# Rescheduling of the top-MLP layers and the pair moves inside the chunk loop, with extra TensorE matmuls before the tail

A Trainium2 kernel in raw Bass, reviewed for correctness before it was run.

## The reference

~~~python
import numpy as np
import jax
import jax.numpy as jnp
def _softmax(x, axis=-1):
    return jax.nn.softmax(x, axis=axis)
def _gelu(x):
    return jax.nn.gelu(x, approximate=True)
def _silu(x):
    return jax.nn.silu(x)
def _sigmoid(x):
    return jax.nn.sigmoid(x)
def _layernorm(x, axis=-1, eps=1e-05):
    m = jnp.mean(x, axis=axis, keepdims=True)
    v = jnp.var(x, axis=axis, keepdims=True)
    return (x - m) / jnp.sqrt(v + eps)
def _scatter_add(tgt, idx, src, axis=0):
    return tgt.at[idx].add(src)
def _segment_sum(src, seg, n):
    return jax.ops.segment_sum(src, seg, n)
kernel_name = 'mk_dlrm_tower_d1_rec_r8_d7e81d'
def setup_inputs(seed: int=0):
    np.random.seed(seed)
    _w = jnp.asarray
    def _rec_inputs():
        import jax
        import jax.numpy as jnp
        _tk = jax.random.key(seed)
        dense_ctx = jax.random.normal(jax.random.fold_in(_tk, 190), (512, 16), jnp.float32)
        ids = jnp.stack([jax.random.randint(jax.random.fold_in(_tk, 200 + f), (512,), 0, v, jnp.int32) for f, v in enumerate([1000, 1000, 1250, 12500, 1000, 1000, 1000, 1000, 1250, 1250, 12500, 1250, 1000, 1000, 12500, 12500, 1000, 12500, 12500, 1000, 1250, 12500, 1250, 12500, 1250, 1000, 1000, 1250, 1250, 1000, 1250, 1250])], axis=1)
        tbl_0 = 0.05 * jax.random.normal(jax.random.fold_in(_tk, 500 + 0), (1000, 256), jnp.float32)
        tbl_1 = 0.05 * jax.random.normal(jax.random.fold_in(_tk, 500 + 1), (1000, 256), jnp.float32)
        tbl_2 = 0.05 * jax.random.normal(jax.random.fold_in(_tk, 500 + 2), (1250, 256), jnp.float32)
        tbl_3 = 0.05 * jax.random.normal(jax.random.fold_in(_tk, 500 + 3), (12500, 256), jnp.float32)
        tbl_4 = 0.05 * jax.random.normal(jax.random.fold_in(_tk, 500 + 4), (1000, 256), jnp.float32)
        tbl_5 = 0.05 * jax.random.normal(jax.random.fold_in(_tk, 500 + 5), (1000, 256), jnp.float32)
        tbl_6 = 0.05 * jax.random.normal(jax.random.fold_in(_tk, 500 + 6), (1000, 256), jnp.float32)
        tbl_7 = 0.05 * jax.random.normal(jax.random.fold_in(_tk, 500 + 7), (1000, 256), jnp.float32)
        tbl_8 = 0.05 * jax.random.normal(jax.random.fold_in(_tk, 500 + 8), (1250, 256), jnp.float32)
        tbl_9 = 0.05 * jax.random.normal(jax.random.fold_in(_tk, 500 + 9), (1250, 256), jnp.float32)
        tbl_10 = 0.05 * jax.random.normal(jax.random.fold_in(_tk, 500 + 10), (12500, 256), jnp.float32)
        tbl_11 = 0.05 * jax.random.normal(jax.random.fold_in(_tk, 500 + 11), (1250, 256), jnp.float32)
        tbl_12 = 0.05 * jax.random.normal(jax.random.fold_in(_tk, 500 + 12), (1000, 256), jnp.float32)
        tbl_13 = 0.05 * jax.random.normal(jax.random.fold_in(_tk, 500 + 13), (1000, 256), jnp.float32)
        tbl_14 = 0.05 * jax.random.normal(jax.random.fold_in(_tk, 500 + 14), (12500, 256), jnp.float32)
        tbl_15 = 0.05 * jax.random.normal(jax.random.fold_in(_tk, 500 + 15), (12500, 256), jnp.float32)
        tbl_16 = 0.05 * jax.random.normal(jax.random.fold_in(_tk, 500 + 16), (1000, 256), jnp.float32)
        tbl_17 = 0.05 * jax.random.normal(jax.random.fold_in(_tk, 500 + 17), (12500, 256), jnp.float32)
        tbl_18 = 0.05 * jax.random.normal(jax.random.fold_in(_tk, 500 + 18), (12500, 256), jnp.float32)
        tbl_19 = 0.05 * jax.random.normal(jax.random.fold_in(_tk, 500 + 19), (1000, 256), jnp.float32)
        tbl_20 = 0.05 * jax.random.normal(jax.random.fold_in(_tk, 500 + 20), (1250, 256), jnp.float32)
        tbl_21 = 0.05 * jax.random.normal(jax.random.fold_in(_tk, 500 + 21), (12500, 256), jnp.float32)
        tbl_22 = 0.05 * jax.random.normal(jax.random.fold_in(_tk, 500 + 22), (1250, 256), jnp.float32)
        tbl_23 = 0.05 * jax.random.normal(jax.random.fold_in(_tk, 500 + 23), (12500, 256), jnp.float32)
        tbl_24 = 0.05 * jax.random.normal(jax.random.fold_in(_tk, 500 + 24), (1250, 256), jnp.float32)
        tbl_25 = 0.05 * jax.random.normal(jax.random.fold_in(_tk, 500 + 25), (1000, 256), jnp.float32)
        tbl_26 = 0.05 * jax.random.normal(jax.random.fold_in(_tk, 500 + 26), (1000, 256), jnp.float32)
        tbl_27 = 0.05 * jax.random.normal(jax.random.fold_in(_tk, 500 + 27), (1250, 256), jnp.float32)
        tbl_28 = 0.05 * jax.random.normal(jax.random.fold_in(_tk, 500 + 28), (1250, 256), jnp.float32)
        tbl_29 = 0.05 * jax.random.normal(jax.random.fold_in(_tk, 500 + 29), (1000, 256), jnp.float32)
        tbl_30 = 0.05 * jax.random.normal(jax.random.fold_in(_tk, 500 + 30), (1250, 256), jnp.float32)
        tbl_31 = 0.05 * jax.random.normal(jax.random.fold_in(_tk, 500 + 31), (1250, 256), jnp.float32)
        _rk = jax.random.fold_in(_tk, 7)
        W_top1 = 0.0441942 * jax.random.normal(jax.random.fold_in(_tk, 801), (512, 512), jnp.float32)
        W_top2 = 0.0441942 * jax.random.normal(jax.random.fold_in(_tk, 802), (512, 256), jnp.float32)
        W_top3 = 0.0625 * jax.random.normal(jax.random.fold_in(_tk, 803), (256, 1), jnp.float32)
        b_top1 = jnp.zeros((512,), jnp.float32)
        b_top2 = jnp.zeros((256,), jnp.float32)
        return (dense_ctx, ids, tbl_0, tbl_1, tbl_2, tbl_3, tbl_4, tbl_5, tbl_6, tbl_7, tbl_8, tbl_9, tbl_10, tbl_11, tbl_12, tbl_13, tbl_14, tbl_15, tbl_16, tbl_17, tbl_18, tbl_19, tbl_20, tbl_21, tbl_22, tbl_23, tbl_24, tbl_25, tbl_26, tbl_27, tbl_28, tbl_29, tbl_30, tbl_31, W_top1, b_top1, W_top2, b_top2, W_top3)
    dense_ctx, ids, tbl_0, tbl_1, tbl_2, tbl_3, tbl_4, tbl_5, tbl_6, tbl_7, tbl_8, tbl_9, tbl_10, tbl_11, tbl_12, tbl_13, tbl_14, tbl_15, tbl_16, tbl_17, tbl_18, tbl_19, tbl_20, tbl_21, tbl_22, tbl_23, tbl_24, tbl_25, tbl_26, tbl_27, tbl_28, tbl_29, tbl_30, tbl_31, W_top1, b_top1, W_top2, b_top2, W_top3 = _rec_inputs()
    def _L0_rec_setup():
        import jax, jax.numpy as jnp
        import numpy as np
        B, N, D = (1024, 32, 256)
        key = jax.random.key(seed)
        x = jax.random.normal(key, (B, N, D), dtype=jnp.float32)
        return {'x': x}
    _L0_rec_all = _L0_rec_setup()
    _L0_rec_in = {k: v for k, v in _L0_rec_all.items() if k in ()}
    del _L0_rec_all
    return {'dense_ctx': dense_ctx, 'ids': ids, 'tbl_0': tbl_0, 'tbl_1': tbl_1, 'tbl_2': tbl_2, 'tbl_3': tbl_3, 'tbl_4': tbl_4, 'tbl_5': tbl_5, 'tbl_6': tbl_6, 'tbl_7': tbl_7, 'tbl_8': tbl_8, 'tbl_9': tbl_9, 'tbl_10': tbl_10, 'tbl_11': tbl_11, 'tbl_12': tbl_12, 'tbl_13': tbl_13, 'tbl_14': tbl_14, 'tbl_15': tbl_15, 'tbl_16': tbl_16, 'tbl_17': tbl_17, 'tbl_18': tbl_18, 'tbl_19': tbl_19, 'tbl_20': tbl_20, 'tbl_21': tbl_21, 'tbl_22': tbl_22, 'tbl_23': tbl_23, 'tbl_24': tbl_24, 'tbl_25': tbl_25, 'tbl_26': tbl_26, 'tbl_27': tbl_27, 'tbl_28': tbl_28, 'tbl_29': tbl_29, 'tbl_30': tbl_30, 'tbl_31': tbl_31, 'W_top1': W_top1, 'b_top1': b_top1, 'W_top2': W_top2, 'b_top2': b_top2, 'W_top3': W_top3}
def reference(dense_ctx, ids, tbl_0, tbl_1, tbl_2, tbl_3, tbl_4, tbl_5, tbl_6, tbl_7, tbl_8, tbl_9, tbl_10, tbl_11, tbl_12, tbl_13, tbl_14, tbl_15, tbl_16, tbl_17, tbl_18, tbl_19, tbl_20, tbl_21, tbl_22, tbl_23, tbl_24, tbl_25, tbl_26, tbl_27, tbl_28, tbl_29, tbl_30, tbl_31, W_top1, b_top1, W_top2, b_top2, W_top3):
    import jax
    import jax.numpy as jnp
    def _L0_rec_ref(x):
        import jax, jax.numpy as jnp
        import numpy as np
        B, N, D = (1024, 32, 256)
        b, n, d = x.shape
        iu, ju = jnp.triu_indices(n, k=1)
        dots = jnp.einsum('bnd,bmd->bnm', x, x)
        return dots[:, iu, ju]
    e = jnp.stack([tbl_0[ids[:, 0]], tbl_1[ids[:, 1]], tbl_2[ids[:, 2]], tbl_3[ids[:, 3]], tbl_4[ids[:, 4]], tbl_5[ids[:, 5]], tbl_6[ids[:, 6]], tbl_7[ids[:, 7]], tbl_8[ids[:, 8]], tbl_9[ids[:, 9]], tbl_10[ids[:, 10]], tbl_11[ids[:, 11]], tbl_12[ids[:, 12]], tbl_13[ids[:, 13]], tbl_14[ids[:, 14]], tbl_15[ids[:, 15]], tbl_16[ids[:, 16]], tbl_17[ids[:, 17]], tbl_18[ids[:, 18]], tbl_19[ids[:, 19]], tbl_20[ids[:, 20]], tbl_21[ids[:, 21]], tbl_22[ids[:, 22]], tbl_23[ids[:, 23]], tbl_24[ids[:, 24]], tbl_25[ids[:, 25]], tbl_26[ids[:, 26]], tbl_27[ids[:, 27]], tbl_28[ids[:, 28]], tbl_29[ids[:, 29]], tbl_30[ids[:, 30]], tbl_31[ids[:, 31]]], axis=1)
    z = _L0_rec_ref(e)
    z = z.reshape(z.shape[0], -1)
    h = jnp.concatenate([z, dense_ctx], axis=1)
    h = jnp.maximum(h @ W_top1 + b_top1, 0.0)
    h = jnp.maximum(h @ W_top2 + b_top2, 0.0)
    y = h @ W_top3
    return y
_drawn_inputs = setup_inputs
def setup_inputs(seed=0):
    import zlib
    import numpy as np
    out = dict(_drawn_inputs(seed))
    spreads = {'b_top1': (0.0, 0.1), 'b_top2': (0.0, 0.1)}
    factors = {}
    for name, (base, spread) in spreads.items():
        noise = np.random.default_rng([zlib.crc32(name.encode()), seed]).standard_normal(out[name].shape)
        drawn = base * np.exp(spread * noise) if base else spread * noise
        out[name] = jnp.asarray(drawn.astype(out[name].dtype))
    for name, factor in factors.items():
        out[name] = (out[name] * factor).astype(out[name].dtype)
    return out
~~~

## The kernel before

This version passed the check below.

~~~python
from contextlib import ExitStack
import concourse.bass as bass
from concourse import mybir
F32 = mybir.dt.float32
F32R = mybir.dt.float32r
I32 = mybir.dt.int32
ALU = mybir.AluOpType
ACT = mybir.ActivationFunctionType
P = 128
QUAD = 32
def table_bases(rows):
    bases, at = [], 0
    for r in rows:
        bases.append(at)
        at += r
    return bases
def dlrm_tower(nc, ids, row_base, tables, dense_t, identity, w1_pairs, w1_dense, b1, w2, b2, w3, out):
    BATCH, F = ids.shape
    D = tables.shape[1]
    H1 = w1_pairs.shape[2]
    H2 = w2.shape[1]
    ND = dense_t.shape[0]
    SPT = P // F
    TILES = BATCH // SPT
    TPU, TPQ, TPC = 2, 4, P // SPT
    UPC, QPC = TPC // TPU, TPC // TPQ
    CHUNKS = TILES // TPC
    KD = D // P
    JJ = F // (P // QUAD)
    N1, N2 = H1 // P, H2 // P
    SPLIT_TILES = 4 * TPQ
    LAG = 2 * TPU
    IDX_GROUP = TPQ
    EARLY_QUADS = 6
    L1_STEP, L1_PER_STEP = 7, 2
    L2_STEP, L3_STEP = 26, 29
    BLOCKS, ACT_BLOCKS = 16, 6
    L1_MATMULS = N1 * (JJ + 1)
    assert D == 2 * P and F == QUAD and H1 == 4 * P and TILES == P and L1_STEP + L1_MATMULS // L1_PER_STEP < L2_STEP
    with ExitStack() as ctx:
        def sb(name, shape, dt=F32):
            return ctx.enter_context(nc.sbuf_tensor(name, shape, dt))
        def psum(name, shape):
            return ctx.enter_context(nc.psum_tensor(name, shape, F32))
        def sem(name):
            return ctx.enter_context(nc.semaphore(name))
        ids_sb = sb("ids_sb", [TILES, P], I32)
        ids_first = sb("ids_first", [P, IDX_GROUP], I32)
        ids_f = sb("ids_f", [TILES, P])
        base_sb = sb("base_sb", [P, 1])
        idx = sb("idx", [P, TILES + TPC], I32)
        idx_now = sb("idx_now", [P, TPC], I32)
        ident = sb("ident", [P, P])
        rows = sb("rows", [P, TPC, D])
        hi_lo = sb("hi_lo", [P, SPLIT_TILES * KD, 2, P], F32R)
        hi_hi = sb("hi_hi", [P, 2, TPQ, P])
        sums = sb("sums", [P, TPC, P])
        pairs = sb("pairs", [P, JJ, P])
        w1_sb = sb("w1_sb", [P, JJ, H1])
        w1d_sb = sb("w1d_sb", [ND, H1])
        dense_sb = sb("dense_sb", [ND, BATCH])
        b1_sb = sb("b1_sb", [P, N1])
        w2_sb = sb("w2_sb", [P, N1, H2])
        b2_sb = sb("b2_sb", [P, N2])
        w3_sb = sb("w3_sb", [P, N2])
        h1 = sb("h1", [P, N1, P])
        h2 = sb("h2", [P, N2, P])
        y = sb("y", [1, BATCH])
        turned = psum("turned", [P, 2, TPU * KD, P])
        gram = psum("gram", [P, 2, TPQ, 2, P])
        p1 = psum("p1", [P, N1, P])
        p2 = psum("p2", [P, 4, P])
        ids_in = sem("ids_in")
        ids_first_in = sem("ids_first_in")
        base_in = sem("base_in")
        ident_in = sem("ident_in")
        weights_in = sem("weights_in")
        ids_float = sem("ids_float")
        ids_turned = sem("ids_turned")
        idx_made = sem("idx_made")
        idx_ready = sem("idx_ready")
        row_in = [sem(f"row_in{s}") for s in range(TPC)]
        units_turned = sem("units_turned")
        units_rounded = sem("units_rounded")
        units_split = sem("units_split")
        quads_multiplied = sem("quads_multiplied")
        quads_copied = sem("quads_copied")
        quads_summed = sem("quads_summed")
        moved_act = sem("moved_act")
        moved_dve = sem("moved_dve")
        p1_done = sem("p1_done")
        h1_ready = sem("h1_ready")
        p2_done = sem("p2_done")
        h2_ready = sem("h2_ready")
        p3_done = sem("p3_done")
        y_ready = sem("y_ready")
        out_done = sem("out_done")
        SPLIT_START, SUM_START, MUL_START = 2, 2, SPLIT_TILES // TPQ
        WEIGHT_DMAS = 7
        block = ctx.enter_context(nc.Block())
        def move_pairs(copy, part, blocks):
            t0, t1 = ((0, EARLY_QUADS * TPQ), (EARLY_QUADS * TPQ, TPC))[part]
            for m in blocks:
                g, q = m // (P // QUAD), m % (P // QUAD)
                src = sums[QUAD * g:QUAD * (g + 1), t0:t1, QUAD * g + JJ * q:QUAD * g + JJ * (q + 1)]
                dst = pairs[QUAD * q:QUAD * (q + 1), :, SPT * t0 + g:SPT * t1:SPT].rearrange("p j t -> p t j")
                last = copy(dst, src)
            return last
        def split_part(u, which):
            at = (u * TPU % SPLIT_TILES) * KD
            return hi_lo[:, at:at + TPU * KD, which, :]
        def last_p1(n):
            return gram[:, n // 2, n % 2 * TPU, 0, :]
        def last_p2(n):
            return (p1, p2)[n][:, 0, :]
        last_p3 = turned[0:1, 0, 0, :]
        @block.sync
        def _(sp):
            with nc.allow_non_contiguous_dma(reason="4 tiles' ids, so that the first gathers can start"):
                sp.dma_start(ids_first[:, :], ids[0:IDX_GROUP * SPT, :].rearrange("(t b) f -> (b f) t", b=SPT)
                             ).then_inc(ids_first_in, 16)
            sp.dma_start(ids_sb[:, :], ids.rearrange("(t b) f -> t (b f)", b=SPT)).then_inc(ids_in, 16)
            sp.dma_start(w1_sb[:, :, :], w1_pairs).then_inc(weights_in, 16)
            sp.dma_start(w2_sb[:, :, :], w2.rearrange("(k p) n -> p k n", p=P)).then_inc(weights_in, 16)
            sp.wait_ge(y_ready, 1 + CHUNKS)
            sp.dma_start(out, y[:, :]).then_inc(out_done, 16)
            sp.wait_ge(out_done, 16)
        @block.gpsimd
        def _(pool):
            with pool.Fori(0, CHUNKS) as c:
                for s in range(TPC):
                    if s % IDX_GROUP == 0:
                        pool.wait_ge(idx_ready, c * (TPC // IDX_GROUP) + s // IDX_GROUP + 1)
                        nc.gpsimd.nop(nofuse=True)
                    pool.indirect_dma_start(rows[:, s, :], None, tables,
                                            bass.IndirectOffsetOnAxis(idx_now[:, s:s + 1], 0)).then_inc(row_in[s], 16)
        @block.tensor
        def _(pe):
            def turn(c, t):
                unit = c * UPC + t // TPU
                if t % TPU == 0:
                    pe.wait_ge(units_split, unit + 1)
                pe.wait_ge(row_in[t], c * 16 + 16)
                for kd in range(KD):
                    last = nc.tensor.transpose(turned[:, t // TPU % 2, t % TPU * KD + kd, :],
                                               rows[:, t, kd * P:(kd + 1) * P], ident[:, :])
                if t % TPU == TPU - 1:
                    last.then_inc(units_turned, 1)
            def multiply(c, t):
                if t % TPU == 0:
                    pe.wait_ge(units_split, c * UPC + (SPLIT_START + t // TPU + 1))
                if t % TPQ == 0:
                    pe.wait_ge(quads_summed, c * QPC + t // TPQ + 1)
                for kd in range(KD):
                    at = (t % SPLIT_TILES) * KD + kd
                    last = nc.tensor.matmul(gram[:, t // TPQ % 2, t % TPQ, :, :].rearrange("p a b -> p (a b)"),
                                            hi_lo[:, at, 0, :], hi_lo[:, at, :, :].rearrange("p a b -> p (a b)"),
                                            start=(kd == 0), stop=(kd == KD - 1))
                if t % TPQ == TPQ - 1:
                    last.then_inc(quads_multiplied, 1)
            def first_layer(c, m0, m1):
                for m in range(m0, min(m1, L1_MATMULS)):
                    if m == 0:
                        pe.wait_ge(weights_in, 16 * WEIGHT_DMAS)
                        pe.wait_ge(moved_act, c * 2 + 2)
                        pe.wait_ge(moved_dve, c * 2 + 2)
                    n, k = m // (JJ + 1), m % (JJ + 1)
                    cols = slice(n * P, (n + 1) * P)
                    if k == 0:
                        nc.tensor.matmul(p1[:, n, :], w1d_sb[:, cols], dense_sb[:, bass.ds(c * P, P)],
                                         start=True, stop=False)
                        continue
                    last = nc.tensor.matmul(p1[:, n, :], w1_sb[:, k - 1, cols], pairs[:, k - 1, :],
                                            start=False, stop=(k == JJ))
                    if m == L1_MATMULS - 1:
                        last.then_inc(p1_done, 1)
            def second_layer(c):
                pe.wait_ge(h1_ready, c + 1)
                pe.wait_ge(y_ready, c + 1)
                for n in range(N2):
                    for k in range(N1):
                        last = nc.tensor.matmul(p2[:, n, :], w2_sb[:, k, n * P:(n + 1) * P], h1[:, k, :],
                                                start=(k == 0), stop=(k == N1 - 1))
                last.then_inc(p2_done, 1)
            def third_layer(c):
                pe.wait_ge(h2_ready, c + 1)
                for k in range(N2):
                    last = nc.tensor.matmul(p2[0:1, 2, :], w3_sb[:, k:k + 1], h2[:, k, :],
                                            start=(k == 0), stop=(k == N2 - 1))
                last.then_inc(p3_done, 1)
            def chunk(c, first):
                for t in range(TPC):
                    turn(c, t)
                    if t >= LAG:
                        multiply(c, t - LAG)
                    elif not first:
                        multiply(c - 1, t - LAG + TPC)
                    if not first and t >= L1_STEP:
                        m = (t - L1_STEP) * L1_PER_STEP
                        first_layer(c - 1, m, m + L1_PER_STEP)
                    if not first and t == L2_STEP:
                        second_layer(c - 1)
                    if not first and t == L3_STEP:
                        third_layer(c - 1)
            nc.tensor.sem_inc(quads_multiplied, MUL_START)
            nc.tensor.sem_inc(p1_done, 1)
            pe.wait_ge(ident_in, 16)
            pe.wait_ge(ids_float, 1)
            nc.tensor.transpose(p2[:, 3, :], ids_f[:, :], ident[:, :]).then_inc(ids_turned, 1)
            chunk(0, True)
            with pe.Fori(1, CHUNKS) as c:
                chunk(c, False)
            c = CHUNKS - 1
            for t in range(TPC - LAG, TPC):
                multiply(c, t)
            pe.wait_ge(moved_act, c * 2 + 2)
            pe.wait_ge(moved_dve, c * 2 + 2)
            for n in range(N1):
                cols = slice(n * P, (n + 1) * P)
                nc.tensor.matmul(last_p1(n), w1d_sb[:, cols], dense_sb[:, c * P:(c + 1) * P], start=True, stop=False)
                for k in range(JJ):
                    last = nc.tensor.matmul(last_p1(n), w1_sb[:, k, cols], pairs[:, k, :],
                                            start=False, stop=(k == JJ - 1))
                last.then_inc(p1_done, 1)
            pe.wait_ge(y_ready, c + 1)
            for k in range(N1):
                pe.wait_ge(h1_ready, c + k + 1)
                for n in range(N2):
                    last = nc.tensor.matmul(last_p2(n), w2_sb[:, k, n * P:(n + 1) * P], h1[:, k, :],
                                            start=(k == 0), stop=(k == N1 - 1))
                    if k == N1 - 1:
                        last.then_inc(p2_done, 1)
            for k in range(N2):
                pe.wait_ge(h2_ready, c + k + 1)
                last = nc.tensor.matmul(last_p3, w3_sb[:, k:k + 1], h2[:, k, :], start=(k == 0), stop=(k == N2 - 1))
            last.then_inc(p3_done, 1)
        @block.scalar
        def _(act):
            def copy(dst, src):
                return nc.scalar.activation(dst, src, ACT.Copy)
            def round_unit(c, u):
                if u % 2 == 0:
                    act.wait_ge(quads_multiplied, c * QPC + u // 2 + 1)
                act.wait_ge(units_turned, c * UPC + u + 1)
                copy(split_part(u, 0), turned[:, u % 2, :, :]).then_inc(units_rounded, 1)
            def copy_quad(c, q):
                act.wait_ge(quads_summed, c * QPC + q + 1)
                act.wait_ge(quads_multiplied, c * QPC + (MUL_START + q + 1))
                copy(hi_hi[:, q % 2, :, :], gram[:, q % 2, :, 0, :]).then_inc(quads_copied, 1)
            def move(c, part):
                if part == 0:
                    act.wait_ge(p1_done, c + 1)
                act.wait_ge(quads_summed, c * QPC + (SUM_START + (EARLY_QUADS, QPC)[part]))
                move_pairs(copy, part, range(0, ACT_BLOCKS)).then_inc(moved_act, 1)
            def chunk(c, first):
                for u in range(UPC):
                    round_unit(c, u)
                    if u % 2 == 1 and u >= 3:
                        copy_quad(c, (u - 3) // 2)
                    if u == 1 and not first:
                        copy_quad(c - 1, QPC - 1)
                    if u == 2 and not first:
                        move(c - 1, 1)
                    if u == 14:
                        move(c, 0)
            act.dma_start(base_sb[:, :], row_base).then_inc(base_in, 16)
            act.dma_start(ident[:, :], identity).then_inc(ident_in, 16)
            act.dma_start(dense_sb[:, :], dense_t).then_inc(weights_in, 16)
            act.dma_start(w1d_sb[:, :], w1_dense).then_inc(weights_in, 16)
            act.dma_start(b1_sb[:, :], b1).then_inc(weights_in, 16)
            act.dma_start(b2_sb[:, :], b2).then_inc(weights_in, 16)
            act.dma_start(w3_sb[:, :], w3).then_inc(weights_in, 16)
            chunk(0, True)
            with act.Fori(1, CHUNKS) as c:
                chunk(c, False)
            copy_quad(CHUNKS - 1, QPC - 1)
            move(CHUNKS - 1, 1)
        @block.vector
        def _(dve):
            def split_unit(c, u):
                dve.wait_ge(units_rounded, c * UPC + u + 1)
                nc.vector.tensor_tensor(split_part(u, 1), turned[:, u % 2, :, :], split_part(u, 0).bitcast(F32),
                                        ALU.subtract).then_inc(units_split, 1)
            def renew_idx(c, g):
                nc.vector.tensor_copy(idx_now[:, g * IDX_GROUP:(g + 1) * IDX_GROUP],
                                      idx[:, bass.ds(c * TPC + (TPC + g * IDX_GROUP), IDX_GROUP)]
                                      ).then_inc(idx_ready, 1)
            def sum_quad(c, q, first):
                if not first and q == 0:
                    dve.wait_ge(moved_act, c * 2 - 1)
                if not first and q == EARLY_QUADS:
                    dve.wait_ge(moved_act, c * 2)
                dve.wait_ge(quads_copied, c * QPC + q + 1)
                nc.vector.scalar_tensor_tensor(out=sums[:, q * TPQ:(q + 1) * TPQ, :], in0=hi_hi[:, q % 2, :, :],
                                               scalar=0.5, in1=gram[:, q % 2, :, 1, :], op0=ALU.mult,
                                               op1=ALU.add).then_inc(quads_summed, 1)
            def move(c, part):
                if part == 0:
                    dve.wait_ge(p1_done, c + 1)
                dve.wait_ge(quads_summed, c * QPC + (SUM_START + (EARLY_QUADS, QPC)[part]))
                move_pairs(nc.vector.tensor_copy, part, range(ACT_BLOCKS, BLOCKS)).then_inc(moved_dve, 1)
            def bias_relu(dst, src, bias, n_cols):
                for n in range(n_cols):
                    last = nc.vector.tensor_scalar(dst[:, n, :], src[:, n, :], bias[:, n:n + 1], 0.0, ALU.add, ALU.max)
                return last
            def finish_h1(c):
                dve.wait_ge(p1_done, c + 2)
                bias_relu(h1, p1, b1_sb, N1).then_inc(h1_ready, 1)
            def finish_h2(c):
                dve.wait_ge(p2_done, c + 1)
                bias_relu(h2, p2, b2_sb, N2).then_inc(h2_ready, 1)
            def finish_y(c):
                dve.wait_ge(p3_done, c + 1)
                nc.vector.tensor_copy(y[:, bass.ds(c * P, P)], p2[0:1, 2, :]).then_inc(y_ready, 1)
            def chunk(c, first):
                for u in range(UPC):
                    split_unit(c, u)
                    if (u + 1) * TPU % IDX_GROUP == 0:
                        renew_idx(c, (u + 1) * TPU // IDX_GROUP - 1)
                    if u % 2 == 1 and u >= 3:
                        sum_quad(c, (u - 3) // 2, first)
                    if u == 1 and not first:
                        sum_quad(c - 1, QPC - 1, False)
                        move(c - 1, 1)
                    if u == L2_STEP // TPU - 2 and not first:
                        dve.wait_ge(weights_in, 16 * WEIGHT_DMAS)
                        finish_h1(c - 1)
                    if u == L2_STEP // TPU and not first:
                        finish_h2(c - 1)
                    if u == 14:
                        move(c, 0)
                    if u == UPC - 1 and not first:
                        finish_y(c - 1)
            nc.vector.sem_inc(units_split, SPLIT_START)
            nc.vector.sem_inc(quads_summed, SUM_START)
            nc.vector.sem_inc(y_ready, 1)
            nc.vector.memset(idx[:, TILES:], 0)
            dve.wait_ge(base_in, 16)
            dve.wait_ge(ids_first_in, 16)
            nc.vector.tensor_scalar(idx_now[:, 0:IDX_GROUP], ids_first[:, :], base_sb[:, 0:1], None,
                                    ALU.add).then_inc(idx_ready, 1)
            dve.wait_ge(ids_in, 16)
            nc.vector.tensor_copy(ids_f[:, :], ids_sb[:, :]).then_inc(ids_float, 1)
            dve.wait_ge(ids_turned, 1)
            nc.vector.tensor_scalar(idx[:, 0:TILES], p2[:, 3, :], base_sb[:, 0:1], None, ALU.add).then_inc(idx_made, 1)
            dve.wait_ge(idx_made, 1)
            nc.vector.tensor_copy(idx_now[:, IDX_GROUP:], idx[:, IDX_GROUP:TPC]
                                  ).then_inc(idx_ready, TPC // IDX_GROUP - 1)
            chunk(0, True)
            with dve.Fori(1, CHUNKS) as c:
                chunk(c, False)
            sum_quad(CHUNKS - 1, QPC - 1, False)
            move(CHUNKS - 1, 1)
            c = CHUNKS - 1
            for n in range(N1):
                dve.wait_ge(p1_done, c + n + 2)
                nc.vector.tensor_scalar(h1[:, n, :], last_p1(n), b1_sb[:, n:n + 1], 0.0, ALU.add,
                                        ALU.max).then_inc(h1_ready, 1)
            for n in range(N2):
                dve.wait_ge(p2_done, c + n + 1)
                nc.vector.tensor_scalar(h2[:, n, :], last_p2(n), b2_sb[:, n:n + 1], 0.0, ALU.add,
                                        ALU.max).then_inc(h2_ready, 1)
            dve.wait_ge(p3_done, c + 1)
            nc.vector.tensor_copy(y[:, c * P:], last_p3).then_inc(y_ready, 1)
def kernel(**inputs):
    import numpy as np
    import concourse.bacc as bacc
    from concourse.bass_utils import run_bass_kernel_spmd
    ids = np.asarray(inputs["ids"])
    fields = ids.shape[1]
    tables = [np.asarray(inputs[f"tbl_{f}"]) for f in range(fields)]
    w1, w2, w3 = (np.asarray(inputs[f"W_top{n}"]) for n in (1, 2, 3))
    n_pairs = fields * (fields - 1) // 2
    row_base = np.tile(np.array(table_bases([len(t) for t in tables]), np.float32), P // fields)[:, None]
    i, j = np.indices((fields, fields))
    a, b = np.minimum(i, j), np.maximum(i, j)
    row = np.where(i == j, n_pairs, a * fields - a * (a + 1) // 2 + b - a - 1)
    padded = np.concatenate([w1[:n_pairs], np.zeros((1, w1.shape[1]), w1.dtype)])
    order = row.reshape(fields, P // QUAD, -1).transpose(1, 0, 2).reshape(P, -1)
    arrays = {
        "ids": ids,
        "row_base": row_base,
        "tables": np.concatenate(tables),
        "dense_t": np.ascontiguousarray(np.asarray(inputs["dense_ctx"]).T),
        "identity": np.eye(P, dtype=np.float32),
        "w1_pairs": padded[order],
        "w1_dense": w1[n_pairs:],
        "b1": np.ascontiguousarray(np.asarray(inputs["b_top1"]).reshape(-1, P).T),
        "w2": w2,
        "b2": np.ascontiguousarray(np.asarray(inputs["b_top2"]).reshape(-1, P).T),
        "w3": np.ascontiguousarray(w3[:, 0].reshape(-1, P).T),
    }
    nc = bacc.Bacc("TRN2", target_bir_lowering=False, num_devices=1)
    args = [nc.dram_tensor(name, a.shape, mybir.dt.from_np(a.dtype), kind="ExternalInput").ap()
            for name, a in arrays.items()]
    out = nc.dram_tensor("out", (1, ids.shape[0]), F32, kind="ExternalOutput").ap()
    dlrm_tower(nc, *args, out)
    result = run_bass_kernel_spmd(nc, [arrays], core_ids=[0]).results[0]["out"]
    return result.reshape(-1, 1)
~~~

## The change

The change spreads the second layer over two TensorE steps, one output block per step, and moves the third layer one step later, so that no step carries eight matmuls at once. VectorE's evacuations of the first and second layers and the early pair move on ScalarE and VectorE now take their units from named constants (`H1_UNIT`, `H2_UNIT`, `MOVE_UNIT`). Before the last chunk's layers, sixteen filler matmuls keep TensorE busy while the final pairs are moved, so that its clock stays up. The arithmetic of the result is meant to stay the same.

~~~diff
--- before.py
+++ after.py
@@ -32,11 +32,14 @@
     LAG = 2 * TPU
     IDX_GROUP = TPQ
     EARLY_QUADS = 6
     L1_STEP, L1_PER_STEP = 7, 2
-    L2_STEP, L3_STEP = 26, 29
+    L2_STEP, L3_STEP = 27, 30
+    L1_MATMULS = N1 * (JJ + 1)
+    MOVE_UNIT = 2 * EARLY_QUADS + 1
+    H1_UNIT, H2_UNIT = (L1_STEP + L1_MATMULS // L1_PER_STEP) // TPU, L3_STEP // TPU - 1
+    FILLERS = 16
     BLOCKS, ACT_BLOCKS = 16, 6
-    L1_MATMULS = N1 * (JJ + 1)
     assert D == 2 * P and F == QUAD and H1 == 4 * P and TILES == P and L1_STEP + L1_MATMULS // L1_PER_STEP < L2_STEP
     with ExitStack() as ctx:
         def sb(name, shape, dt=F32):
             return ctx.enter_context(nc.sbuf_tensor(name, shape, dt))
@@ -173,16 +176,17 @@
                     last = nc.tensor.matmul(p1[:, n, :], w1_sb[:, k - 1, cols], pairs[:, k - 1, :],
                                             start=False, stop=(k == JJ))
                     if m == L1_MATMULS - 1:
                         last.then_inc(p1_done, 1)
-            def second_layer(c):
-                pe.wait_ge(h1_ready, c + 1)
-                pe.wait_ge(y_ready, c + 1)
-                for n in range(N2):
-                    for k in range(N1):
-                        last = nc.tensor.matmul(p2[:, n, :], w2_sb[:, k, n * P:(n + 1) * P], h1[:, k, :],
-                                                start=(k == 0), stop=(k == N1 - 1))
-                last.then_inc(p2_done, 1)
+            def second_layer(c, n):
+                if n == 0:
+                    pe.wait_ge(h1_ready, c + 1)
+                    pe.wait_ge(y_ready, c + 1)
+                for k in range(N1):
+                    last = nc.tensor.matmul(p2[:, n, :], w2_sb[:, k, n * P:(n + 1) * P], h1[:, k, :],
+                                            start=(k == 0), stop=(k == N1 - 1))
+                if n == N2 - 1:
+                    last.then_inc(p2_done, 1)
             def third_layer(c):
                 pe.wait_ge(h2_ready, c + 1)
                 for k in range(N2):
                     last = nc.tensor.matmul(p2[0:1, 2, :], w3_sb[:, k:k + 1], h2[:, k, :],
@@ -197,10 +201,10 @@
                         multiply(c - 1, t - LAG + TPC)
                     if not first and t >= L1_STEP:
                         m = (t - L1_STEP) * L1_PER_STEP
                         first_layer(c - 1, m, m + L1_PER_STEP)
-                    if not first and t == L2_STEP:
-                        second_layer(c - 1)
+                    if not first and L2_STEP <= t < L2_STEP + N2:
+                        second_layer(c - 1, t - L2_STEP)
                     if not first and t == L3_STEP:
                         third_layer(c - 1)
             nc.tensor.sem_inc(quads_multiplied, MUL_START)
             nc.tensor.sem_inc(p1_done, 1)
@@ -212,8 +216,11 @@
                 chunk(c, False)
             c = CHUNKS - 1
             for t in range(TPC - LAG, TPC):
                 multiply(c, t)
+            for _ in range(FILLERS):
+                nc.tensor.matmul(turned[:, 0, 0:2, :].rearrange("p a b -> p (a b)"), hi_lo[:, 0, 0, :],
+                                 hi_lo[:, 0, :, :].rearrange("p a b -> p (a b)"), start=True, stop=True)
             pe.wait_ge(moved_act, c * 2 + 2)
             pe.wait_ge(moved_dve, c * 2 + 2)
             for n in range(N1):
                 cols = slice(n * P, (n + 1) * P)
@@ -260,9 +267,9 @@
                     if u == 1 and not first:
                         copy_quad(c - 1, QPC - 1)
                     if u == 2 and not first:
                         move(c - 1, 1)
-                    if u == 14:
+                    if u == MOVE_UNIT:
                         move(c, 0)
             act.dma_start(base_sb[:, :], row_base).then_inc(base_in, 16)
             act.dma_start(ident[:, :], identity).then_inc(ident_in, 16)
             act.dma_start(dense_sb[:, :], dense_t).then_inc(weights_in, 16)
@@ -321,14 +328,14 @@
                         sum_quad(c, (u - 3) // 2, first)
                     if u == 1 and not first:
                         sum_quad(c - 1, QPC - 1, False)
                         move(c - 1, 1)
-                    if u == L2_STEP // TPU - 2 and not first:
+                    if u == H1_UNIT and not first:
                         dve.wait_ge(weights_in, 16 * WEIGHT_DMAS)
                         finish_h1(c - 1)
-                    if u == L2_STEP // TPU and not first:
+                    if u == H2_UNIT and not first:
                         finish_h2(c - 1)
-                    if u == 14:
+                    if u == MOVE_UNIT:
                         move(c, 0)
                     if u == UPC - 1 and not first:
                         finish_y(c - 1)
             nc.vector.sem_inc(units_split, SPLIT_START)
~~~

## The check

The check is the build for the chip, then a run in the instruction-level simulator with its race detector on. The run must end, and the outputs must be finite and agree with the reference within bounds. The ways it can end:

A. it passes
B. a data race: two accesses to the same memory (SBUF, PSUM or DRAM) that nothing orders, a PSUM bank conflict among them
C. a semaphore race: a wait that different increments can meet, or an increment or clear that is not ordered with a wait and can change what the wait sees
D. deadlock or hang: instructions wait on each other for ever, whether the build finds the cycle, the simulator stops, or the run times out
E. NaN or inf turns up in an output or on the way
F. wrong values: finite, but they differ from the reference by more than the check allows
G. a read of memory that was never written or still holds another tile's data, or an access out of bounds
H. the build refuses the kernel: no space, an operand or instruction that the hardware rules do not allow, or a check of the builder such as low-precision accumulation
I. the chip stops the program with an error

## The review, before the run

Constants: TPC=32, UPC=16, QPC=8, CHUNKS=4, N1=4, N2=2, JJ=8, L1_MATMULS=36. Hence `MOVE_UNIT`=13, `H1_UNIT`=(7+18)//2=12, `H2_UNIT`=14, L2_STEP=27 and L3_STEP=30. The assert holds: 25 < 27. Every new name is defined before its use.

**Fillers, the only new memory accesses.** They write `turned[:, 0, 0:2, :]`, which is 1 KiB of one bank. The last readers of that bank are `round_unit(3, 14)` on ScalarE and `split_unit(3, 14)` on VectorE.
- Just before the fillers, `multiply(3, 30)` waits `units_split` >= 48+2+15+1 = 66. That is the initial 2 plus all 64 splits.
- Each split waits on `units_rounded`, so ScalarE's reads are ordered through it as well.
- The `hi_lo` slot 0 they read was last written by unit 8 of chunk 3, under the same wait, so it is initialised and stable.
- Dtypes and the 128x256 shape match the `gram` matmul.
- All sixteen use `start=True, stop=True` on TensorE, which completes matmuls in program order. The only later user of the bank is `last_p3`, on the same engine, which opens with its own start.
- VectorE reads `last_p3` only after `p3_done`.

**Second layer, p2 bank.** Block n=0 runs at step 27 and n=1 at step 28. The waits on `h1_ready` and `y_ready` precede n=0. Only n=1 increments `p2_done`, so there is still one increment per chunk. The n=0 group is closed before n=1's start clears the bank's written bits, and its data stay. VectorE does not touch the bank between the steps, because `finish_h2` waits `p2_done`. The third layer waits `h2_ready`, after that read. The next second layer waits `y_ready`, after `finish_y`.

**First layer, p1 bank.** `finish_h1(c-1)` at unit 12 waits `p1_done` >= c+1, which step 24 supplies. The next write of p1 waits `moved_dve` 2c+2. VectorE raises that in the following chunk, after this read.

**Early move at unit 13.** `move(c, 0)` needs `quads_summed` >= 8c+8, that is 2 initial, 8c earlier and six of this chunk. On VectorE `sum_quad(c, 5)` runs in unit 13 before the move, and the wait covers the same-engine read after write. On ScalarE `copy_quad(c, 5)` precedes the move, so ScalarE does not wait for a sum that lacks its own copy. `p1_done` >= c+1 still protects `pairs` from the previous chunk's layer. For c=0 the initial increment satisfies it.

**Cycles between engines.**
- PE step 27 waits for h1, from VectorE unit 12. That needs turns 24 and 25, and quad 4, multiplied by step 23.
- Unit 13 needs turns 26 and 27, and quad 5, whose last multiply is in step 27 before `second_layer`.
- Step 28 needs unit 12 split and quad 4 summed.
- Unit 14 needs turns 28 and 29, and `p2_done` from step 28.
- Step 30 needs unit 13 split, then h2 from unit 14.
- Unit 15 needs turns 30 and 31, and quad 6, multiplied by step 31. `finish_y` then follows step 30's third layer.

Every dependency points to earlier work.

**Tail counts.** `p1_done` is 4 before the tail, and VectorE waits 5..8. `h1_ready`, `p2_done` and `h2_ready` are 3, and their tail waits start at 4. The fillers increment nothing.

`sums` reuse is unchanged: quad 0 waits `moved_act` 2c-1 and quad 6 waits 2c. Index renewal and gathers are unchanged. No operand of the result changed, so the numerics are the same.

The filler block deserves the least trust, because it reuses a bank that two other engines read shortly before. The wait for 66 closes that.

Chances: A 94%, B 2.5%, C 0.5%, D 1%, E 0.3%, F 0.7%, G 0.3%, H 0.5%, I 0.2%.
Forecast: A.

## The result

The version passed the check.

## Which parts matter

Each of these was run through the same check:

- the change without its part at lines 216 to 216 (from `pe.wait_ge(moved_act, c * 2 + 2)`) of the kernel before: passed the check

## Why

The run passed. The change without the filler block passed too, so the rescheduling holds on its own, and the fillers supply no ordering that the check needs and break none that it sees. No run isolates the other parts. The slips below are worked out from the code and were not run.

**Fillers.** They write `turned[:, 0, 0:2, :]`, whose last readers on other engines are unit 14's round on ScalarE and split on VectorE. In the loop before them, `multiply(c, t)` with c=3, t=30 waits `units_split` for 48+2+15+1 = 66. That is the two initial counts plus all 64 splits. `split_unit` itself starts with `dve.wait_ge(units_rounded, c * UPC + u + 1)`, so the ScalarE reads are covered as well. The same wait makes `hi_lo` slot 0 stable. The later `last_p3` in that bank is on the same engine and opens its own group.

Had the fillers aimed at `gram`, they would have raced. They stand before `pe.wait_ge(moved_act, c * 2 + 2)`, and at that point TensorE knows chunk 3's quads summed only through quad 5. `copy_quad` and `sum_quad` may still be reading quads 6 and 7.

**Early move.** `MOVE_UNIT = 2 * EARLY_QUADS + 1` is 13. `move(c, 0)` waits `quads_summed` for 8c+2+6, so quad 5 must be summed. `sum_quad(c, 5)` falls in u=13, from `(u - 3) // 2`, and stands before the move in the unit. ScalarE's `copy_quad(c, 5)` stands before its move too. Without the `+ 1`, VectorE would wait at unit 12 for an increment it makes itself at unit 13, which is a deadlock.

**Third layer.** `H2_UNIT` is 30//2 - 1 = 14. Unit 14's split needs turns 28 and 29, both before step 30, where `third_layer` waits `h2_ready`.

Without the `- 1`, `finish_h2` would follow unit 15's split. In code order on TensorE, step 30's wait for `h2_ready` precedes `turn(c, 31)`. On VectorE, `split_unit(c, 15)` would precede `finish_h2`. VectorE would then wait, through ScalarE, for turn 31, while TensorE at step 30 waited for VectorE.

**First and second layers.** The first layer's last matmul, m=35, is issued at step 24. `H1_UNIT` is 12, whose split needs turns 24 and 25. Both precede step 27, where `second_layer` waits `h1_ready`.

**Split second layer.** The `n == 0` block waits for `h1_ready` and `y_ready`. The first group is complete before the second group's start. That start clears written bits over the bank, not data. VectorE does not read p2 between the two, because `finish_h2` waits `p2_done`.

`if n == N2 - 1:` keeps one increment per chunk, so `p2_done` is 3 before the tail, where VectorE waits 4 and 5. With an increment on each block it would be 6, and VectorE could read `last_p2` while TensorE still writes it.

**Not settled.** Nothing shown tells whether the change is faster, or whether sixteen fillers are the right number. No margin of the output against the bounds is shown. Values should be unchanged, since each result keeps its operands and its order of accumulation.

## On a chip

The check gives no verdict on the fillers' purpose. The Trainium skill, "TensorE: Matmul & The Clock Gate", says the PE clock follows activity in a free-running window of about 3.4 µs, so the gain depends on the phase at run time and has to be measured on a chip. The orderings rest on semaphore waits in the code and on program order within an engine, not on instruction durations; no chip run is shown.

## The review in hindsight

The forecast of A was right. Two steps decided it.

The first was counting the wait in front of the fillers: "`multiply(3, 30)` waits `units_split` >= 48+2+15+1 = 66. That is the initial 2 plus all 64 splits." This closed the one new memory access against both other engines. The run without the fillers agrees that the verdict does not hang on them.

The second was the walk through "Cycles between engines". It listed, for steps 27, 28 and 30 and units 13 to 15, which turn, split and quad each one needs. The change moved waits among three in-order engines, so a deadlock was the natural failure, and each dependency was shown to point to earlier work.

The review also kept the single `p2_done` increment tied to the tail counts. No real flaw is found in its steps. It did not say how narrow the unit choices are: one unit later for `finish_h2`, or one earlier for the early move, would by the code close a cycle (not run).

## What to carry to other kernels

When work moves between steps of a software pipeline with hand-written waits, list for each moved wait the step or unit that raises it and confirm that the raising engine can get there without the waiter. When one function is split into several calls, check that each semaphore still rises once per trip, and carry the total into the tail's waits. For matmuls issued only to keep TensorE busy, find on every engine the last access, read or write, to the PSUM bank they overwrite, and the wait already passed that covers it.
